# A change to a kernel

A Trainium2 kernel in raw Bass. Each change is traced through the code before it is run; then its result is given, and at the end why.

## The inputs

From the reference program:

~~~python
kernel_name = 'mk_adaln_d1_jaxref_r4_7e2388'
~~~

The reference program's inputs, by name, type and shape:

~~~text
L0_attn_query: float32 [4, 2048, 256]
L0_attn_Wq: float32 [256, 256]
L0_attn_Wk: float32 [256, 256]
L0_attn_Wv: float32 [256, 256]
L0_attn_Wo: float32 [256, 256]
L0_attn_lambda_q1: float32 [8]
L0_attn_lambda_k1: float32 [8]
L0_attn_lambda_q2: float32 [8]
L0_attn_lambda_k2: float32 [8]
L0_attn_subln_w: float32 [16]
L0_ffn_weight: float32 [256, 256]
L0_c: float32 [4, 256]
L0_wmod: float32 [256, 1536]
~~~

## The kernel

This version passes the check below. Parts that the changes do not touch are left out, as marked.

~~~python
from contextlib import ExitStack
import numpy as np
import concourse.bass as bass
from concourse import mybir
ALU = mybir.AluOpType
ACT = mybir.ActivationFunctionType
AX = mybir.AxisListType
F32 = mybir.dt.float32
BF16 = mybir.dt.bfloat16
P = 128
def wait_alone(eng, sem, value, passed):
    eng.wait_ge(sem, value)
    eng.sem_inc(passed, 1)
class Chain:
    def __init__(self, eng, sem, start, passed=None):
        self.eng, self.sem, self.start, self.count, self.passed = eng, sem, start, 0, passed
    def then(self, instruction):
        self.count += 1
        instruction.then_inc(self.sem, 1)
        self.eng.wait_ge(self.sem, self.start + self.count)
        if self.passed:
            self.eng.sem_inc(self.passed, 1)
def adaln_diff_attention(nc, x, wqT, wkT, wvT, woT, lq1, lk1, lq2, lk2, subln, wfT, cT, wmod, out):
    B, T, E = x.shape
    HD = lq1.shape[0]
    VD = 2 * HD
    NH = E // VD
    NS = 2 * NH
    NG = NS // 4
    CH = 512
    NC = T // CH
    NB = T // P
    BPC = CH // P
    EC = E // P
    PAIRS = 2
    SLOTS = 3
    PRING = 4
    LAG = 2
    VW = 32
    PARTS = 3
    UNITS = NC * NB
    BODY = 2 * UNITS
    SEGS = 2 * NC
    GP = NG // 2
    assert GP == NC
    QK_ROWS = [(0, 0), (0, 1), (1, 0), (1, 1), (0, 2), (2, 0)]
    KQ = HD * len(QK_ROWS)
    KS_ROWS = 64
    BOX = NC + 1
    HEADROOM = 20.0
    MAX_SLACK = 80.0
    MAX_SIZE = 256.0
    LAMBDA_INIT = float(0.8 - 0.6 * np.exp(-0.3 * 12))
    SCALING = float(np.float32(HD ** -0.5))
    EPS = 1e-5
    A_STEPS, E_STEPS = 8, 6
    STEP_UNITS = [NB * (n // 2) + (9, 13)[n % 2] for n in range(A_STEPS + E_STEPS)]
    M_STEPS = 8 + 1 + NC
    M_GROUPS = {3: [0, 1, 2], 4: [3, 4, 5], 5: [6, 7, 8], 6: [9, 10, 11]}
    M_UNITS = {NB * s + 10 + k: i for s, steps in M_GROUPS.items() for k, i in enumerate(steps)} | {NB * 6 + 14: 12}
    S_LINKS, E_LINKS, P_LINKS = 7, 6, 4
    M_LINKS = 2 + 4 + 8 + 1 + P_LINKS * NC
    GROUP_LOADS = 2 * 2 * len(QK_ROWS) + 2 + 1
    ROW_LOADS = 2 * 2 * len(QK_ROWS)
    EXACT_LOADS = (NG + 1) * ROW_LOADS + 1 + 2
    A_STORES = 4 + NG
    DMA = 16
    q_scr = nc.dram_tensor("q_scr", [B, PARTS, E, T], BF16, kind="Internal").ap()
    k_scr = nc.dram_tensor("k_scr", [B, PARTS, E, T], BF16, kind="Internal").ap()
    v_scr = nc.dram_tensor("v_scr", [B, NG, P, NB, 2 * VW], F32, kind="Internal").ap()
    m_scr = nc.dram_tensor("m_scr", [B, PARTS, NS, T], BF16, kind="Internal").ap()
    attn_scr = nc.dram_tensor("attn_scr", [B, E, T], F32, kind="Internal").ap()
    mod_scr = nc.dram_tensor("mod_scr", [B, 6, E], F32, kind="Internal").ap()
    with ExitStack() as ctx:
        def sb(name, shape, dt=F32):
            return ctx.enter_context(nc.sbuf_tensor(name, shape, dt))
        def sem(name):
            return ctx.enter_context(nc.semaphore(name))
# ... lines 79 to 88 left out
        gate_sign = sb("gate_sign", [B, E])
        w_sum = sb("w_sum", [P, 1])
        w_scale = sb("w_scale", [P, 1])
        w_half = sb("w_half", [P, 2])
        w_low = sb("w_low", [P, EC, E])
        lam_in = sb("lam_in", [P, 4, HD])
        lam_prod = sb("lam_prod", [P, 2, HD])
        lam_sum = sb("lam_sum", [P, 2])
        lam_exp = sb("lam_exp", [P, 2])
        coef = sb("coef", [P, 1])
        subln_sb = sb("subln_sb", [2 * 32, VD])
        keys = [sb(f"keys{i}", [P, PAIRS, T], BF16) for i in range(2)]
        queries = [sb(f"queries{i}", [P, PAIRS, T], BF16) for i in range(2)]
        values = [sb(f"values{i}", [P, NB, 2, VW]) for i in range(2)]
        probs = sb("probs", [P, PRING, PAIRS, 2, CH])
        seg_t = sb("seg_t", [P, CH // 32, 32])
        seg_r = sb("seg_r", [P, CH // 32])
        seg_rc = sb("seg_rc", [P, CH // 32])
        seg_w = sb("seg_w", [P, CH // 32, VD])
# ... lines 108 to 146 left out
        m_size = sb("m_size", [P, 4, EC])
        m_slack = sb("m_slack", [P, NB * NS])
        m_crit = sb("m_crit", [P, 3])
        m_worst = sb("m_worst", [1, 1])
        m_flag = sb("m_flag", [1, 1], mybir.dt.int32)
        m_cols = sb("m_cols", [P, NB, NS])
        m_rows = w_low[0:NS, :, :].rearrange("p c f -> p (c f)")
        m_parts = wmod_sb[0:NS, :, :].rearrange("p c f -> p (c f)").bitcast(BF16).rearrange("p (i t) -> p i t", i=PARTS)
        ps = ctx.enter_context(nc.psum_tensor("ps", [P, 8, 512], F32))
        slots = [ps[:, 2 * s:2 * s + 2, :] for s in range(SLOTS)]
        pv = ps[:, 6, :]
        aux = ps[:, 7, :]
        sp_passed, pool_passed, pe_passed, dve_passed = (sem(f"{e}_passed") for e in ("sp", "pool", "pe", "dve"))
        consts_set = sem("consts_set")
        ident_set = sem("ident_set")
        weights_loaded = sem("weights_loaded")
        small_loaded = sem("small_loaded")
        c_exp_done = sem("c_exp_done")
        start_chain = sem("start_chain")
        silu_done = sem("silu_done")
        mod_product = sem("mod_product")
# ... lines 168 to 213 left out
        m_stored = sem("m_stored")
        group_loaded = [sem(f"group_loaded{i}") for i in range(2)]
        scores_ready = sem("scores_ready")
        exp_done = sem("exp_done")
        pv_done = sem("pv_done")
        pv_read = sem("pv_read")
        s_chain = sem("s_chain")
# ... lines 221 to 227 left out
        def _(sp):
# ... lines 229 to 238 left out
            def inside(value, most, why):
                return nc.s_assert_within(value, 0, most, skip_runtime_bounds_check_because=why)
            def a_load(b, tc):
                sp.dma_start(a_x[:, :, :], x[bass.ds(b, 1), bass.ds(tc * CH, CH), :].rearrange("o (n p) e -> p (o n) e", p=P)).then_inc(a_loaded, DMA)
            def a_columns(b):
                for c in range(EC):
                    sp.dma_start(a_cols[:, :, c], mod_scr[bass.ds(b, 1), 0:2, c * P:(c + 1) * P].rearrange("o k p -> p (o k)"), allow_slow_non_contiguous=True).then_inc(a_cols_loaded, DMA)
            def a_store_qk(job, b, tc, i):
                wait_alone(sp, a_split, (job + 1) * 4 + i + 1, sp_passed)
                dst = (q_scr, k_scr)[i // 2]
                c = i % 2
                sp.dma_start(dst[bass.ds(b, 1), :, c * P:(c + 1) * P, bass.ds(tc * CH, CH)].rearrange("o s p t -> p (o s) t"),
                             a_parts[:, i, :, :]).then_inc(a_stored, DMA)
            def a_store_v(job, b, tc):
                sp.wait_ge(a_evacuated, (job + 1) * A_STEPS)
                for g in range(NG):
                    sp.dma_start(v_scr[bass.ds(b, 1), g, :, bass.ds(tc * BPC, BPC), :].rearrange("o p n w -> p (o n) w"),
                                 a_v[:, g, :, :, :].rearrange("p n h w -> p n (h w)")).then_inc(a_stored, DMA)
            def a_wait(jobs):
                wait_alone(sp, a_stored, (jobs + 1) * A_STORES * DMA, sp_passed)
            def e_loads(b, tc):
                for c in range(EC):
                    sp.dma_start(e_attn[:, c, :], attn_scr[bass.ds(b, 1), c * P:(c + 1) * P, bass.ds(tc * CH, CH)].rearrange("o p t -> p (o t)")).then_inc(e_loaded, DMA)
                sp.dma_start(e_x[:, :, :], x[bass.ds(b, 1), bass.ds(tc * CH, CH), :].rearrange("o (n p) e -> p (o n) e", p=P)).then_inc(e_loaded, DMA)
            def e_modulation(b):
                for c in range(EC):
                    sp.dma_start(e_cols[:, :, c], mod_scr[bass.ds(b, 1), 3:5, c * P:(c + 1) * P].rearrange("o k p -> p (o k)"), allow_slow_non_contiguous=True).then_inc(e_mod_loaded, DMA)
                for i, kind in enumerate((2, 5)):
                    sp.dma_start(e_gate[:, i, :], mod_scr[bass.ds(b, 1), kind, :].broadcast_to([P, E])).then_inc(e_mod_loaded, DMA)
            def e_store(job, b, tc):
                sp.wait_ge(e_evacuated, (job + 1) * E_STEPS)
                sp.dma_start(out[bass.ds(b, 1), bass.ds(tc * CH, CH), :].rearrange("o (n p) e -> p (o n) e", p=P), e_y[:, :, :]).then_inc(e_stored, DMA)
            def rows_of(b, g, buf, loaded):
                for half in range(2):
                    for r, (qp, kp) in enumerate(QK_ROWS):
                        at = 64 * half + HD * r
                        for tile, scr, part in ((queries[buf], q_scr, qp), (keys[buf], k_scr, kp)):
                            src = scr[bass.ds(b, 1), part, bass.ds(g * 4 * HD + half * 2 * HD, 2 * HD), :]
                            sp.dma_start(tile[at:at + HD, :, :], src.rearrange("o (s d) t -> d (o s) t", d=HD)).then_inc(loaded, DMA)
            def group_rows(b, g, buf):
                rows_of(b, g, buf, group_loaded[buf])
                src = v_scr[bass.ds(b, 1), bass.ds(g, 1), :, :, :]
                sp.dma_start(values[buf][:, :, :, :].rearrange("p n h w -> p n (h w)"),
                             src.rearrange("o u p n w -> p (o u n) w")).then_inc(group_loaded[buf], DMA)
            def maxima_rows(b, g, buf, loaded):
                for half in range(2):
                    at = 64 * half + KQ
                    src = m_scr[bass.ds(b, 1), :, bass.ds(g * 4 + half * 2, 2), :]
                    sp.dma_start(queries[buf][at:at + PARTS, :, :], src.rearrange("o i s t -> (o i) s t")).then_inc(loaded, DMA)
            def group_maxima(b, g, buf):
                maxima_rows(b, g, buf, group_loaded[buf])
            def m_store(b, done, value, stored):
                wait_alone(sp, done, value, sp_passed)
                sp.dma_start(m_scr[bass.ds(b, 1), :, :, :].rearrange("o i s t -> s (o i) t"), m_parts[:, :, :]).then_inc(stored, DMA)
# ... lines 293 to 308 left out
            group_maxima(0, 0, 0)
            exact_runs = sp.alloc_register("sp_exact_runs")
            sp.reg_mov(exact_runs, 0)
            with sp.Fori(0, B) as b:
                wait_alone(sp, m_flag_set, b + 1, sp_passed)
                exact = sp.value_load(m_flag[0:1, 0:1], min_val=0, max_val=1)
                with sp.If(exact > 0):
                    runs = sp.snap(exact_runs, min_val=0, max_val=B - 1)
                    wait_alone(sp, group_loaded[0], (b * GP + 1) * (GROUP_LOADS * DMA), sp_passed)
                    with sp.Fori(0, NG) as g:
                        rows_of(b, g, 0, m_rows_loaded)
                        wait_alone(sp, m_scores, (runs * NG + g + 1) * (4 * NB), sp_passed)
                    rows_of(b, 0, 0, m_rows_loaded)
                    m_store(b, exact_done, runs + 1, m_rows_loaded)
# ... lines 323 to 326 left out
                with sp.Fori(0, GP) as gp:
                    body = b * GP + gp
                    ejob = (body + (B - 1) * GP) % (B * GP)
                    after, before = (b + 1) % B, (b + B - 1) % B
                    group_rows(b, gp * 2 + 1, 1)
# ... lines 332 to 336 left out
                    for s in range(SEGS):
# ... lines 338 to 344 left out
                        if s == 6:
                            with sp.If(b < B - 1):
                                with sp.If(gp == GP - 1):
                                    m_store(after, m_done, b + 2, m_stored)
                                    sp.wait_ge(m_stored, (b + 2) * DMA)
                                    group_maxima(after, 0, 0)
                        if s == 7:
                            with sp.If(b > 0):
                                e_store(ejob, before, gp)
                            with sp.If(b < B - 1):
                                with sp.If(gp < GP - 1):
                                    a_load(after, inside(gp + 1, NC - 1, "inside If(gp < GP - 1)"))
                            with sp.If(b < B - 2):
                                with sp.If(gp == GP - 1):
                                    a_columns((b + 2) % B)
                                    a_load((b + 2) % B, 0)
                        sp.wait_ge(seg_done, body * SEGS + s + 1)
                        sp.dma_start(attn_scr[bass.ds(b, 1), bass.ds((gp * 2 + s // NC) * 32, 32), (s % NC) * CH:(s % NC + 1) * CH].rearrange("o p t -> p (o t)"),
                                     seg_o[:, :]).then_inc(seg_stored, DMA)
                        if s == NC:
                            with sp.If(gp < GP - 1):
                                sp.wait_ge(pv_done, body * BODY + UNITS)
                                g = inside(gp * 2 + 2, NG - 1, "inside If(gp < GP - 1)")
                                group_rows(b, g, 0)
                                group_maxima(b, g, 0)
                            with sp.If(b < B - 1):
                                a_wait(body + NC + 1)
                                with sp.If(gp == GP - 1):
                                    sp.wait_ge(pv_done, body * BODY + UNITS)
                                    group_rows(after, 0, 0)
                wait_alone(sp, seg_stored, (b + 1) * (GP * SEGS * DMA), sp_passed)
            e_modulation(B - 1)
            e_loads(B - 1, 0)
            with sp.Fori(0, NC) as tc:
                with sp.If(tc < NC - 1):
                    sp.wait_ge(e_evacuated, ((B - 1) * NC + tc) * E_STEPS + 2)
                    e_loads(B - 1, inside(tc + 1, NC - 1, "inside If(tc < NC - 1)"))
                e_store((B - 1) * NC + tc, B - 1, tc)
            sp.wait_ge(e_stored, (B * NC + 1) * DMA)
        @block.gpsimd
        def _(pool):
# ... lines 386 to 389 left out
            nc.gpsimd.affine_select(out=ident[:, :], in_=ident[:, :], compare_op=ALU.not_equal, fill=1.0, base=0,
                                    pattern=[[-1, P]], channel_multiplier=1).then_inc(ident_set, 1)
            for buf in range(2):
                nc.gpsimd.memset(keys[buf][:, :, :], 1.0).then_inc(consts_set, 1)
                nc.gpsimd.memset(queries[buf][:, :, :], 0.0).then_inc(consts_set, 1)
            nc.gpsimd.memset(head_mask[:, :], 1.0).then_inc(ident_set, 1)
            pool.wait_ge(ident_set, 3)
# ... lines 397 to 404 left out
            def a_power(job):
                pool.wait_ge(a_var, job + 1)
                nc.gpsimd.tensor_tensor(a_rstd[:, :], a_ve[:, :], neg_half[:, 0:BPC], ALU.pow).then_inc(a_rstd_done, 1)
            def a_split_parts(job, i):
                src = a_qk[:, i, :]
                link = Chain(pool, a_pool_chain, (job - NC) * 12 + i * 3, pool_passed)
                wait_alone(pool, a_evacuated, job * A_STEPS + 3 + i, pool_passed)
                if i == 0:
                    wait_alone(pool, a_stored, (job + 1) * A_STORES * DMA, pool_passed)
                link.then(nc.gpsimd.tensor_copy(a_parts[:, i, 0, :], src))
                link.then(nc.gpsimd.tensor_tensor(a_rest[:, :], src, a_parts[:, i, 0, :], ALU.subtract))
                link.then(nc.gpsimd.tensor_copy(a_parts[:, i, 1, :], a_rest[:, :]))
                nc.gpsimd.tensor_tensor(a_parts[:, i, 2, :], a_rest[:, :], a_parts[:, i, 1, :], ALU.subtract).then_inc(a_split, 1)
                wait_alone(pool, a_split, (job + 1) * 4 + i + 1, pool_passed)
            def a_split_with_scalar(job, i):
                src = a_qk[:, i, :]
                wait_alone(pool, a_head, job * 4 + i + 1, pool_passed)
                nc.gpsimd.tensor_tensor(a_rest[:, :], src, a_parts[:, i, 0, :], ALU.subtract).then_inc(a_rest_done, 1)
                wait_alone(pool, a_middle, job * 4 + i + 1, pool_passed)
                nc.gpsimd.tensor_tensor(a_parts[:, i, 2, :], a_rest[:, :], a_parts[:, i, 1, :], ALU.subtract).then_inc(a_split, 1)
                wait_alone(pool, a_split, (job + 1) * 4 + i + 1, pool_passed)
            def e_power(job):
                pool.wait_ge(e_var, job + 1)
                nc.gpsimd.tensor_tensor(e_rstd[:, :], e_ve[:, :], neg_half[:, 0:BPC], ALU.pow).then_inc(e_rstd_done, 1)
# ... lines 429 to 434 left out
            with pool.Fori(0, B) as b:
                with pool.Fori(0, GP) as gp:
                    body = b * GP + gp
                    ejob = (body + (B - 1) * GP) % (B * GP)
                    with pool.If(b < B - 1):
                        a_power(body + NC)
# ... lines 441 to 449 left out
                        nc.gpsimd.tensor_tensor(seg_rs[:, :], seg_ms[:, :], neg_half[0:64, :], ALU.pow).then_inc(seg_rs_done, 1)
            with pool.Fori(0, NC) as tc:
                e_power((B - 1) * NC + tc)
        @block.scalar
        def _(act):
            act.wait_ge(small_loaded, 6 * DMA)
            nc.scalar.activation(c_exp[:, :, :], c_sb[:, :, :], ACT.Exp, scale=-1.0).then_inc(c_exp_done, 1)
            act.wait_ge(lam_sum_done, 1)
            nc.scalar.activation(lam_exp[:, :], lam_sum[:, :], ACT.Exp).then_inc(lam_exp_done, 1)
            with act.Fori(0, NC) as tc:
                for i in range(4):
                    act.wait_ge(a_evacuated, tc * A_STEPS + 3 + i)
                    if i == 0:
                        act.wait_ge(a_stored, (tc + 1) * A_STORES * DMA)
                    nc.scalar.activation(a_parts[:, i, 0, :], a_qk[:, i, :], ACT.Copy).then_inc(a_head, 1)
                    act.wait_ge(a_rest_done, tc * 4 + i + 1)
                    nc.scalar.activation(a_parts[:, i, 1, :], a_rest[:, :], ACT.Copy).then_inc(a_middle, 1)
            with act.Fori(0, B * GP) as body:
                for n in range(2 * BODY):
                    u = n // PAIRS
                    act.wait_ge(scores_ready, body * (2 * BODY) + n + 1)
                    if n % PAIRS == 0 and u >= PRING:
                        act.wait_ge(pv_done, body * BODY + u - PRING + 1)
                    nc.scalar.activation(probs[:, u % PRING, n % PAIRS, :, :], slots[n % SLOTS], ACT.Exp).then_inc(exp_done, 1)
        @block.tensor
        def _(pe):
            pe.wait_ge(weights_loaded, 6 * DMA)
            pe.wait_ge(silu_done, 1)
            for k in range(3):
                for c in range(EC):
                    last = nc.tensor.matmul(ps[0:B, k, :], silu[:, c, :], wmod_sb[:, c, k * 512:(k + 1) * 512], start=(c == 0), stop=(c == EC - 1))
            last.then_inc(mod_product, 1)
            pe.wait_ge(w_sum_done, 1)
            pe.wait_ge(consts_set, 8)
            nc.tensor.matmul(ps[:, 3, 0:1], ones[:, :], w_sum[:, :], start=True, stop=True).then_inc(w_total, 1)
            pe.wait_ge(ident_set, 2)
            pe.wait_ge(setup_done, 1)
            def transposes(src, c, bank):
                for n in range(BPC):
                    last = nc.tensor.transpose(bank[:, n * P:(n + 1) * P], src[:, n, c * P:(c + 1) * P], ident[:, :])
                return last
            def token_products(hT, w, n0, bank):
                for n in range(n0, n0 + 2):
                    for c in range(EC):
                        last = nc.tensor.matmul(bank[:, (n - n0) * E:(n - n0 + 1) * E], hT[:, c, n * P:(n + 1) * P], w[:, c, :],
                                                start=(c == 0), stop=(c == EC - 1))
                return last
            def a_step(job, i, banks=(aux, aux)):
                bank = banks[i % 2]
                if i == 0:
                    pe.wait_ge(a_normed, job + 1)
                elif i <= 2 or banks[0] is banks[1]:
                    pe.wait_ge(a_evacuated, job * A_STEPS + i)
                else:
                    pe.wait_ge(a_evacuated, job * A_STEPS + i - 1)
                if i < 2:
                    last = transposes(normed, i, bank)
                elif i < 6:
                    w = (wq, wk)[(i - 2) // 2]
                    f = (i - 2) % 2
                    for c in range(EC):
                        last = nc.tensor.matmul(bank, w[:, c, f * P:(f + 1) * P], a_hT[:, c, :], start=(c == 0), stop=(c == EC - 1))
                else:
                    last = token_products(a_hT, wv, (i - 6) * 2, bank)
                last.then_inc(a_product, 1)
            def e_step(job, i, banks=(aux, aux)):
                bank = banks[i % 2]
                behind = 0 if banks[0] is banks[1] else 1
                if i == 0:
                    pe.wait_ge(e_loaded, (job + 1) * 3 * DMA)
                    pe.wait_ge(e_open, job + 1)
                elif i == 4:
                    pe.wait_ge(e_evacuated, job * E_STEPS + 4)
                elif i > behind:
                    pe.wait_ge(e_evacuated, job * E_STEPS + i - behind)
                if i < 2:
                    last = token_products(e_attn, wo, i * 2, bank)
                elif i < 4:
                    pe.wait_ge(e_normed, job + 1)
                    last = transposes(normed, i - 2, bank)
                else:
                    last = token_products(e_hT, wf, (i - 4) * 2, bank)
                last.then_inc(e_product, 1)
            def m_transposes(k):
                for n in range(BPC):
                    last = nc.tensor.transpose(aux[0:NS, n * P:(n + 1) * P], m_cols[:, k * BPC + n, :], ident[:, :])
                return last
            def m_step(m, i):
                if i == 0:
                    pe.wait_ge(m_open, m + 1)
                if i < 8:
                    for blk in (2 * i, 2 * i + 1):
                        for c in range(EC):
                            at = (blk % 2) * (NS * BOX) + c * (NS // EC) * BOX
                            for sign in range(2):
                                last = nc.tensor.matmul(aux[:, at:at + (NS // EC) * BOX], q_sign[:, c, sign, blk * P:(blk + 1) * P],
                                                        box_w[:, c, sign, :, :].rearrange("p h k -> p (h k)"), start=(sign == 0), stop=(sign == 1))
                elif i == 8:
                    pe.wait_ge(m_crit_done, m + 1)
                    last = nc.tensor.transpose(aux[0:1, 0:P], m_crit[:, 0:1], ident[:, :])
                else:
                    last = m_transposes(i - 9)
                last.then_inc(m_product, 1)
            def scores(body, u, n):
                buf, tc, blk = u // UNITS, u // NB % NC, u % NB
                if n >= SLOTS:
                    pe.wait_ge(exp_done, body * (2 * BODY) + n - SLOTS + 1)
                for half in range(2):
                    at = 64 * half
                    last = nc.tensor.matmul(slots[n % SLOTS][:, half, :], keys[buf][at:at + KS_ROWS, n % PAIRS, blk * P:(blk + 1) * P],
                                            queries[buf][at:at + KS_ROWS, n % PAIRS, tc * CH:(tc + 1) * CH], start=True, stop=True)
                last.then_inc(scores_ready, 1)
            def weighted(body, u):
                buf, blk, seg = u // UNITS, u % NB, u // NB
                if blk == 0:
                    pe.wait_ge(pv_read, body * SEGS + seg + 1)
                pe.wait_ge(exp_done, body * (2 * BODY) + PAIRS * (u + 1))
                for pair in range(PAIRS):
                    for half in range(2):
                        j = 32 * (2 * pair + half)
                        last = nc.tensor.matmul(pv[j:j + VW, :], values[buf][:, blk, half, :], probs[:, u % PRING, pair, half, :],
                                                start=(blk == 0), stop=(blk == NB - 1))
                last.then_inc(pv_done, 1)
            with pe.Fori(0, NC) as tc:
                for i in range(A_STEPS):
                    a_step(tc, i, (aux, pv))
                pe.wait_ge(a_evacuated, tc * A_STEPS + A_STEPS - 1)
            pe.wait_ge(a_evacuated, NC * A_STEPS)
            for i in range(M_STEPS):
                if i > 0:
                    pe.wait_ge(m_evacuated, i)
                m_step(0, i)
            exact_runs = pe.alloc_register("pe_exact_runs")
            pe.reg_mov(exact_runs, 0)
            with pe.Fori(0, B) as b:
                wait_alone(pe, m_flag_set, b + 1, pe_passed)
                exact = pe.value_load(m_flag[0:1, 0:1], min_val=0, max_val=1)
                with pe.If(exact > 0):
                    runs = pe.snap(exact_runs, min_val=0, max_val=B - 1)
                    wait_alone(pe, m_evacuated, (b + 1) * M_STEPS, pe_passed)
                    wait_alone(pe, pv_read, b * (GP * SEGS) + 1, pe_passed)
                    with pe.Fori(0, NG) as g:
                        pe.wait_ge(m_rows_loaded, (runs * EXACT_LOADS + (g + 1) * ROW_LOADS) * DMA)
                        for n in range(4 * NB):
                            head, blk = n // NB, n % NB
                            pair, at = head // 2, 64 * (head % 2)
                            pe.wait_ge(m_reduced, (runs * NG + g) * (4 * NB) + n + 1)
                            for k in range(NC):
                                last = nc.tensor.matmul(ps[:, 4 * (n % 2) + k, :], queries[0][at:at + KQ, pair, blk * P:(blk + 1) * P],
                                                        keys[0][at:at + KQ, pair, k * CH:(k + 1) * CH], start=True, stop=True)
                            last.then_inc(m_scores, 1)
                    wait_alone(pe, m_reduced, (runs + 1) * NG * (4 * NB) + 2, pe_passed)
                    for k in range(NC):
                        if k > 0:
                            pe.wait_ge(exact_evacuated, runs * NC + k)
                        m_transposes(k).then_inc(exact_product, 1)
                    wait_alone(pe, exact_evacuated, (runs + 1) * NC, pe_passed)
                    wait_alone(pe, m_rows_loaded, (runs + 1) * (EXACT_LOADS * DMA), pe_passed)
                    pe.reg_add(exact_runs, exact_runs, 1)
                with pe.Fori(0, GP) as gp:
                    body = b * GP + gp
                    ejob = (body + (B - 1) * GP) % (B * GP)
                    for u in range(BODY + LAG):
                        if u < BODY:
                            if u % UNITS == 0:
                                buf = u // UNITS
                                pe.wait_ge(group_loaded[buf], (body + 1) * (GROUP_LOADS * DMA))
                            for n in (PAIRS * u, PAIRS * u + 1):
                                scores(body, u, n)
                        if u >= LAG:
                            weighted(body, u - LAG)
                        if u in M_UNITS:
                            i = M_UNITS[u]
                            with pe.If(b < B - 1):
                                with pe.If(gp == GP - 1):
                                    if i > 0:
                                        pe.wait_ge(m_evacuated, (b + 1) * M_STEPS + i)
                                    if i in (0, 3):
                                        pe.wait_ge(a_evacuated, (body + NC) * A_STEPS + (7 if i == 0 else 8))
                                    if i in (3, 6, 9, 12):
                                        with pe.If(b > 0):
                                            pe.wait_ge(e_evacuated, ejob * E_STEPS + {3: 1, 6: 3, 9: 5, 12: 6}[i])
                                    m_step(b + 1, i)
                        if u in STEP_UNITS:
                            i = STEP_UNITS.index(u)
                            if i % 2 == 1 and i // 2 in M_GROUPS:
                                with pe.If(b < B - 1):
                                    with pe.If(gp == GP - 1):
                                        pe.wait_ge(m_evacuated, (b + 1) * M_STEPS + M_GROUPS[i // 2][-1] + 1)
                            if i < A_STEPS:
                                with pe.If(b < B - 1):
                                    a_step(body + NC, i)
                            elif i < A_STEPS + E_STEPS:
                                with pe.If(b > 0):
                                    e_step(ejob, i - A_STEPS)
            with pe.Fori(0, NC) as tc:
                for i in range(E_STEPS):
                    e_step((B - 1) * NC + tc, i, (aux, pv))
        @block.vector
        def _(dve):
            V = nc.vector
            link = Chain(dve, start_chain, 0)
            dve.wait_ge(c_exp_done, 1)
            link.then(V.tensor_scalar(c_exp[:, :, :], c_exp[:, :, :], 1.0, None, ALU.add))
            link.then(V.reciprocal(c_exp[:, :, :], c_exp[:, :, :]))
            V.tensor_tensor(silu[:, :, :], c_sb[:, :, :], c_exp[:, :, :], ALU.mult).then_inc(silu_done, 1)
            lam4 = lam_in[:, :, :].rearrange("p (i j) d -> p i j d", j=2)
            link.then(V.tensor_tensor(lam_prod[:, :, :], lam4[:, :, 0, :], lam4[:, :, 1, :], ALU.mult))
            V.tensor_reduce(lam_sum[:, :], lam_prod[:, :, :], axis=AX.X, op=ALU.add).then_inc(lam_sum_done, 1)
            dve.wait_ge(weights_loaded, 6 * DMA)
            V.tensor_reduce(w_sum[:, :], wf[:, :, :], axis=AX.XY, op=ALU.add, apply_absolute_value=True).then_inc(w_sum_done, 1)
# ... lines 661 to 675 left out
            V.tensor_scalar(w_half[:, 0:1], w_scale[:, :], 0.5, None, ALU.mult)
            link.then(V.tensor_scalar(w_half[:, 1:2], w_scale[:, :], -0.5, None, ALU.mult))
            V.tensor_scalar(w_low[:, :, :], wf[:, :, :], w_half[:, 1:2], w_scale[:, :], ALU.is_lt, ALU.mult)
            link.then(V.tensor_scalar(wf[:, :, :], wf[:, :, :], w_half[:, 0:1], w_scale[:, :], ALU.is_gt, ALU.mult))
            link.then(V.tensor_tensor(wf[:, :, :], wf[:, :, :], w_low[:, :, :], ALU.subtract))
            V.memset(e_open_t[:, :], 0.0).then_inc(pv_read, 1)
            link.then(V.memset(seg_r[:, :], 0.0))
            V.memset(seg_rc[:, :], 0.0).then_inc(m_reduced, 2)
            V.memset(m_worst[:, :], 0.0).then_inc(a_split, 4)
            V.memset(seg_ss[:, :], 0.0).then_inc(a_stored, A_STORES * DMA)
            V.memset(m_size[:, 0, :], 0.0).then_inc(e_stored, DMA)
            V.memset(stats[:, 0, :], 0.0).then_inc(setup_done, 1)
            dve.wait_ge(setup_done, 1)
            def norm(link, src, ve, rstd, var_sem, rstd_sem, job, done):
                for n in range(BPC):
                    last = V.bn_stats(stats[:, n, :], src[:, n, :])
                link.then(last)
                dve.sem_inc(dve_passed, 1)
                for n in range(BPC):
# ... lines 695 to 701 left out
            def a_norm(job):
                dve.wait_ge(a_loaded, (job + 1) * DMA)
                norm(Chain(dve, a_chain, job * 2), a_x, a_ve, a_rstd, a_var, a_rstd_done, job, a_normed)
            def a_bounds(job, i, tc):
                c = i % 2
                wait_alone(dve, a_evacuated, job * A_STEPS + 3 + i, dve_passed)
                src, at = a_qk[:, i, :], bass.ds(tc, 1)
                if i < 2:
                    for sign, op in enumerate((ALU.max, ALU.min)):
                        V.tensor_scalar(q_sign[:, c, sign, bass.ds(tc * CH, CH)], src, 0.0, None, op)
                    last = V.tensor_reduce(a_qabs[:, c, at], src, axis=AX.X, op=ALU.max, apply_absolute_value=True)
                else:
                    V.tensor_reduce(box[:, c, 0, at], src, axis=AX.X, op=ALU.max)
                    V.tensor_reduce(box[:, c, 1, at], src, axis=AX.X, op=ALU.min)
                    last = V.tensor_reduce(a_sum[:, c, at], src, axis=AX.X, op=ALU.add)
                last.then_inc(a_bounded, 1)
                wait_alone(dve, a_bounded, job * 4 + i + 1, dve_passed)
            def a_evacuate(job, i, m, tc, banks=(aux, aux)):
# ... lines 720 to 729 left out
                elif i < 6:
                    last = V.tensor_scalar(a_qk[:, i - 2, :], bank, SCALING if i < 4 else 1.0, None, ALU.mult)
                else:
                    for n in range(2):
                        last = V.tensor_copy(a_v[:, :, (i - 6) * 2 + n, :, 0:VD], bank[:, n * E:(n + 1) * E].rearrange("p (g h d) -> p g h d", g=NG, h=2))
# ... lines 735 to 737 left out
            def e_evacuate(job, i, m, banks=(aux, aux)):
# ... lines 739 to 749 left out
                if i in (2, 3):
                    V.tensor_scalar(e_hT[:, i - 2, :], bank, e_cols[:, 1, i - 2:i - 1], e_cols[:, 0, i - 2:i - 1], ALU.mult, ALU.add).then_inc(e_evacuated, 1)
                    return
                gate, base, dst = (0, e_x, e_x2) if i < 2 else (1, e_x2, e_y)
                link.then(V.tensor_tensor(e_tmp[:, :, :], two, e_gate[:, gate:gate + 1, :].broadcast_to([P, 2, E]), ALU.mult))
                V.tensor_tensor(dst[:, n0:n0 + 2, :], e_tmp[:, :, :], base[:, n0:n0 + 2, :], ALU.add).then_inc(e_evacuated, 1)
                wait_alone(dve, e_evacuated, job * E_STEPS + i + 1, dve_passed)
                if i == 1:
                    norm(link, e_x2, e_ve, e_rstd, e_var, e_rstd_done, job, e_normed)
            def segment(body, s):
                NQ = CH // 32
                link = Chain(dve, s_chain, (body * SEGS + s) * S_LINKS)
                if s:
                    wait_alone(dve, seg_stored, (body * SEGS + s) * DMA, dve_passed)
                else:
                    with dve.If(body > 0):
                        wait_alone(dve, seg_stored, body * (SEGS * DMA), dve_passed)
                dve.wait_ge(pv_done, body * BODY + (s + 1) * NB)
                V.transpose(seg_t[:, :, :].rearrange("p c d -> p (c d)"), pv).then_inc(pv_read, 1)
                dve.wait_ge(pv_read, body * SEGS + s + 2)
                link.then(V.reciprocal(seg_r[:, :], seg_t[:, :, VD]))
                link.then(V.tensor_scalar(seg_rc[:, :], seg_r[:, :], coef[:, 0:1], None, ALU.mult))
                link.then(V.tensor_tensor(seg_w[:, :, :], seg_t[:, :, 0:VD], seg_rc[:, :].rearrange("p (c o) -> p c o", o=1).broadcast_to([P, NQ, VD]), ALU.mult))
                link.then(V.tensor_copy(seg_w2[:, :, :], seg_w[64:128, :, :]))
                link.then(V.tensor_tensor(seg_d[:, :, :], seg_w[0:64, :, :], seg_w2[:, :, :], ALU.add))
                link.then(V.tensor_tensor(seg_sq[:, :, :], seg_d[:, :, :], seg_d[:, :, :], ALU.mult))
                link.then(V.tensor_reduce(seg_ss[0:64, :], seg_sq[:, :, :], axis=AX.X, op=ALU.add))
# ... lines 777 to 787 left out
            HH = NS // EC
            def m_prepare(m):
# ... lines 790 to 804 left out
                link.then(V.tensor_reduce(m_crit[:, 1:2], m_size[:, 0, :], axis=AX.X, op=ALU.max))
                return link
            def m_evacuate(link, m, i):
                wait_alone(dve, m_product, m * M_STEPS + i + 1, dve_passed)
# ... lines 809 to 817 left out
                elif i == 8:
                    V.tensor_reduce(m_worst[:, :], aux[0:1, 0:P], axis=AX.X, op=ALU.max).then_inc(m_evacuated, 1)
                    wait_alone(dve, m_evacuated, m * M_STEPS + 9, dve_passed)
                    V.tensor_scalar(m_flag[:, :], m_worst[:, :], MAX_SLACK, None, ALU.is_gt).then_inc(m_flag_set, 1)
                else:
                    V.tensor_scalar(m_rows, aux[0:NS, :], -1.0, HEADROOM, ALU.mult, ALU.add).then_inc(m_evacuated, 1)
                    wait_alone(dve, m_evacuated, m * M_STEPS + i + 1, dve_passed)
# ... lines 825 to 827 left out
            def maxima_parts(link, k):
                at = slice(k * CH, (k + 1) * CH)
                link.then(V.tensor_copy(m_parts[:, 0, at], m_rows))
                link.then(V.tensor_tensor(m_rows, m_rows, m_parts[:, 0, at], ALU.subtract))
                link.then(V.tensor_copy(m_parts[:, 1, at], m_rows))
                link.then(V.tensor_tensor(m_parts[:, 2, at], m_rows, m_parts[:, 1, at], ALU.subtract))
            a_norm(0)
            with dve.Fori(0, NC) as tc:
# ... lines 836 to 842 left out
            for i in range(M_STEPS):
                m_evacuate(link, 0, i)
            assert link.count == M_LINKS, link.count
            exact_runs = dve.alloc_register("dve_exact_runs")
            dve.reg_mov(exact_runs, 0)
            with dve.Fori(0, B) as b:
                wait_alone(dve, m_flag_set, b + 1, dve_passed)
                exact = dve.value_load(m_flag[0:1, 0:1], min_val=0, max_val=1)
                with dve.If(exact > 0):
                    runs = dve.snap(exact_runs, min_val=0, max_val=B - 1)
                    with dve.Fori(0, NG) as g:
                        for n in range(4 * NB):
                            head, blk = n // NB, n % NB
                            shead = 2 * (head % 2) + head // 2
                            wait_alone(dve, m_scores, (runs * NG + g) * (4 * NB) + n + 1, dve_passed)
                            V.tensor_reduce(m_cols[:, blk, bass.ds(g * 4 + shead, 1)], ps[:, 4 * (n % 2):4 * (n % 2) + 4, :], axis=AX.XY, op=ALU.max).then_inc(m_reduced, 1)
                    link = Chain(dve, exact_chain, runs * (P_LINKS * NC), dve_passed)
                    wait_alone(dve, m_stored, (b + 1) * DMA, dve_passed)
# ... lines 861 to 867 left out
                    dve.reg_add(exact_runs, exact_runs, 1)
                with dve.Fori(0, GP) as gp:
                    body = b * GP + gp
                    ejob = (body + (B - 1) * GP) % (B * GP)
                    with dve.If(b < B - 1):
                        a_norm(body + NC)
                    for s in range(SEGS):
                        if s == 3:
                            with dve.If(b < B - 1):
                                with dve.If(gp == GP - 1):
                                    link = m_prepare(b + 1)
                        for i in (2 * s, 2 * s + 1):
# ... lines 880 to 882 left out
                            elif i < A_STEPS + E_STEPS:
                                with dve.If(b > 0):
                                    e_evacuate(ejob, i - A_STEPS, b - 1)
                            if i % 2 == 0 and s in M_GROUPS:
                                with dve.If(b < B - 1):
                                    with dve.If(gp == GP - 1):
                                        if s == 6:
                                            wait_alone(dve, m_stored, (b + 1) * DMA, dve_passed)
                                        for k in M_GROUPS[s]:
                                            m_evacuate(link, b + 1, k)
                            if i == 13:
                                with dve.If(b < B - 1):
                                    with dve.If(gp == GP - 1):
                                        m_evacuate(link, b + 1, M_STEPS - 1)
                        segment(body, s)
# ... lines 898 to 900 left out
_OUTS = [((4, 2048, 256), "float32")]
def kernel(**inputs):
# ... lines 903 to 915 left out
    for name, a in laid:
        a = np.ascontiguousarray(a)
        arrays[f"in_{name}_dram"] = a
        args.append(nc.dram_tensor(f"in_{name}_dram", a.shape, mybir.dt.from_np(a.dtype), kind="ExternalInput").ap())
    for i, (shape, dtype) in enumerate(_OUTS):
        args.append(nc.dram_tensor(f"out_{i}_dram", shape, mybir.dt.from_np(np.dtype(dtype)), kind="ExternalOutput").ap())
# ... lines 922 to 925 left out
~~~

## The check

Each version is built for the chip and then run in the instruction-level simulator with its race detector on. The run must end, and the outputs must be finite and agree with the reference within bounds. A version can fail by a data race, a semaphore race, a deadlock, NaN or inf, wrong values, a read of memory that it has not written, or a refusal by the build. The simulator fills memory that was never written with NaN and refuses most reads of bytes that still belong to an earlier tile.

## Change 1, to the kernel above

~~~diff
--- before.py
+++ after.py
@@ -95,6 +95,7 @@
         lam_prod = sb("lam_prod", [P, 2, HD])
         lam_sum = sb("lam_sum", [P, 2])
         lam_exp = sb("lam_exp", [P, 2])
+        act_open = sb("act_open", [P, 2])
         coef = sb("coef", [P, 1])
         subln_sb = sb("subln_sb", [2 * 32, VD])
         keys = [sb(f"keys{i}", [P, PAIRS, T], BF16) for i in range(2)]
@@ -155,6 +156,9 @@
         ps = ctx.enter_context(nc.psum_tensor("ps", [P, 8, 512], F32))
         slots = [ps[:, 2 * s:2 * s + 2, :] for s in range(SLOTS)]
         pv = ps[:, 6, :]
+        def slot_of(n):
+            assert 2 * BODY % SLOTS == 1
+            return n % SLOTS if n < 2 * BODY - 1 else 1
         aux = ps[:, 7, :]
         sp_passed, pool_passed, pe_passed, dve_passed = (sem(f"{e}_passed") for e in ("sp", "pool", "pe", "dve"))
         consts_set = sem("consts_set")
@@ -363,14 +367,14 @@
                                      seg_o[:, :]).then_inc(seg_stored, DMA)
                         if s == NC:
                             with sp.If(gp < GP - 1):
-                                sp.wait_ge(pv_done, body * BODY + UNITS)
+                                sp.wait_ge(pv_done, PRING + body * BODY + UNITS)
                                 g = inside(gp * 2 + 2, NG - 1, "inside If(gp < GP - 1)")
                                 group_rows(b, g, 0)
                                 group_maxima(b, g, 0)
                             with sp.If(b < B - 1):
                                 a_wait(body + NC + 1)
                                 with sp.If(gp == GP - 1):
-                                    sp.wait_ge(pv_done, body * BODY + UNITS)
+                                    sp.wait_ge(pv_done, PRING + body * BODY + UNITS)
                                     group_rows(after, 0, 0)
                 wait_alone(sp, seg_stored, (b + 1) * (GP * SEGS * DMA), sp_passed)
             e_modulation(B - 1)
@@ -456,6 +460,7 @@
             nc.scalar.activation(c_exp[:, :, :], c_sb[:, :, :], ACT.Exp, scale=-1.0).then_inc(c_exp_done, 1)
             act.wait_ge(lam_sum_done, 1)
             nc.scalar.activation(lam_exp[:, :], lam_sum[:, :], ACT.Exp).then_inc(lam_exp_done, 1)
+            nc.scalar.activation(act_open[:, :], lam_sum[:, :], ACT.Exp).then_inc(exp_done, SLOTS)
             with act.Fori(0, NC) as tc:
                 for i in range(4):
                     act.wait_ge(a_evacuated, tc * A_STEPS + 3 + i)
@@ -468,9 +473,9 @@
                 for n in range(2 * BODY):
                     u = n // PAIRS
                     act.wait_ge(scores_ready, body * (2 * BODY) + n + 1)
-                    if n % PAIRS == 0 and u >= PRING:
-                        act.wait_ge(pv_done, body * BODY + u - PRING + 1)
-                    nc.scalar.activation(probs[:, u % PRING, n % PAIRS, :, :], slots[n % SLOTS], ACT.Exp).then_inc(exp_done, 1)
+                    if n % PAIRS == 0:
+                        act.wait_ge(pv_done, body * BODY + u + 1)
+                    nc.scalar.activation(probs[:, u % PRING, n % PAIRS, :, :], slots[slot_of(n)], ACT.Exp).then_inc(exp_done, 1)
         @block.tensor
         def _(pe):
             pe.wait_ge(weights_loaded, 6 * DMA)
@@ -552,18 +557,17 @@
                 last.then_inc(m_product, 1)
             def scores(body, u, n):
                 buf, tc, blk = u // UNITS, u // NB % NC, u % NB
-                if n >= SLOTS:
-                    pe.wait_ge(exp_done, body * (2 * BODY) + n - SLOTS + 1)
+                pe.wait_ge(exp_done, body * (2 * BODY) + n + 1 + (n in (1, 2 * BODY - 1)))
                 for half in range(2):
                     at = 64 * half
-                    last = nc.tensor.matmul(slots[n % SLOTS][:, half, :], keys[buf][at:at + KS_ROWS, n % PAIRS, blk * P:(blk + 1) * P],
+                    last = nc.tensor.matmul(slots[slot_of(n)][:, half, :], keys[buf][at:at + KS_ROWS, n % PAIRS, blk * P:(blk + 1) * P],
                                             queries[buf][at:at + KS_ROWS, n % PAIRS, tc * CH:(tc + 1) * CH], start=True, stop=True)
                 last.then_inc(scores_ready, 1)
             def weighted(body, u):
                 buf, blk, seg = u // UNITS, u % NB, u // NB
                 if blk == 0:
                     pe.wait_ge(pv_read, body * SEGS + seg + 1)
-                pe.wait_ge(exp_done, body * (2 * BODY) + PAIRS * (u + 1))
+                pe.wait_ge(exp_done, SLOTS + body * (2 * BODY) + PAIRS * (u + 1))
                 for pair in range(PAIRS):
                     for half in range(2):
                         j = 32 * (2 * pair + half)
@@ -581,10 +585,16 @@
                 m_step(0, i)
             exact_runs = pe.alloc_register("pe_exact_runs")
             pe.reg_mov(exact_runs, 0)
+            behind = pe.alloc_register("pe_behind")
+            pe.reg_mov(behind, 0)
             with pe.Fori(0, B) as b:
                 wait_alone(pe, m_flag_set, b + 1, pe_passed)
                 exact = pe.value_load(m_flag[0:1, 0:1], min_val=0, max_val=1)
                 with pe.If(exact > 0):
+                    with pe.If(b > 0):
+                        for u in range(BODY - LAG, BODY):
+                            weighted(b * GP - 1, u)
+                        pe.reg_mov(behind, 0)
                     runs = pe.snap(exact_runs, min_val=0, max_val=B - 1)
                     wait_alone(pe, m_evacuated, (b + 1) * M_STEPS, pe_passed)
                     wait_alone(pe, pv_read, b * (GP * SEGS) + 1, pe_passed)
@@ -609,15 +619,17 @@
                 with pe.Fori(0, GP) as gp:
                     body = b * GP + gp
                     ejob = (body + (B - 1) * GP) % (B * GP)
-                    for u in range(BODY + LAG):
-                        if u < BODY:
-                            if u % UNITS == 0:
-                                buf = u // UNITS
-                                pe.wait_ge(group_loaded[buf], (body + 1) * (GROUP_LOADS * DMA))
-                            for n in (PAIRS * u, PAIRS * u + 1):
-                                scores(body, u, n)
+                    for u in range(BODY):
+                        if u % UNITS == 0:
+                            buf = u // UNITS
+                            pe.wait_ge(group_loaded[buf], (body + 1) * (GROUP_LOADS * DMA))
+                        for n in (PAIRS * u, PAIRS * u + 1):
+                            scores(body, u, n)
                         if u >= LAG:
                             weighted(body, u - LAG)
+                        else:
+                            with pe.If(pe.snap(behind, min_val=0, max_val=1) > 0):
+                                weighted(body - 1, BODY - LAG + u)
                         if u in M_UNITS:
                             i = M_UNITS[u]
                             with pe.If(b < B - 1):
@@ -642,6 +654,9 @@
                             elif i < A_STEPS + E_STEPS:
                                 with pe.If(b > 0):
                                     e_step(ejob, i - A_STEPS)
+                    pe.reg_mov(behind, 1)
+            for u in range(BODY - LAG, BODY):
+                weighted(B * GP - 1, u)
             with pe.Fori(0, NC) as tc:
                 for i in range(E_STEPS):
                     e_step((B - 1) * NC + tc, i, (aux, pv))
@@ -682,6 +697,7 @@
             link.then(V.memset(seg_r[:, :], 0.0))
             V.memset(seg_rc[:, :], 0.0).then_inc(m_reduced, 2)
             V.memset(m_worst[:, :], 0.0).then_inc(a_split, 4)
+            V.memset(seg_t[:, :, :], 0.0).then_inc(pv_done, PRING)
             V.memset(seg_ss[:, :], 0.0).then_inc(a_stored, A_STORES * DMA)
             V.memset(m_size[:, 0, :], 0.0).then_inc(e_stored, DMA)
             V.memset(stats[:, 0, :], 0.0).then_inc(setup_done, 1)
@@ -764,7 +780,7 @@
                 else:
                     with dve.If(body > 0):
                         wait_alone(dve, seg_stored, body * (SEGS * DMA), dve_passed)
-                dve.wait_ge(pv_done, body * BODY + (s + 1) * NB)
+                dve.wait_ge(pv_done, PRING + body * BODY + (s + 1) * NB)
                 V.transpose(seg_t[:, :, :].rearrange("p c d -> p (c d)"), pv).then_inc(pv_read, 1)
                 dve.wait_ge(pv_read, body * SEGS + s + 2)
                 link.then(V.reciprocal(seg_r[:, :], seg_t[:, :, VD]))
~~~

### Trace

1. Hunks in order.
- `act_open`, an SBUF tensor `[P, 2]`: 8 bytes per partition.
- `slot_of(n)`: maps n to a score slot (two banks each, banks 0-5); n = 255 goes to slot 1.
- SP: two `pv_done` waits gain `PRING`.
- ACT setup: an Exp of `lam_sum` into `act_open`, adding 3 to `exp_done`.
- ACT loop: the `pv_done` wait is unconditional for even n, at `body * BODY + u + 1`; the slot comes from `slot_of`.
- PE `scores`: an `exp_done` wait on every n, with one extra at n = 1 and 255.
- PE `weighted`: its wait gains `SLOTS`.
- PE: a register `behind`; a flush of units 126 and 127 in the exact branch.
- PE loop: `BODY` trips instead of `BODY + LAG`; the last two weighted units of a body move into u = 0 and 1 of the next body; a final flush follows.
- DVE: a memset of `seg_t` adding 4 to `pv_done`; the wait in `segment` gains `PRING`.

2. Sizes. T = 2048 gives NC = 4, NB = 16, UNITS = 64, BODY = 128, SEGS = 8. GP = NC gives NG = 8. B = 4, so there are 16 bodies. 2 * BODY = 256 and 256 % 3 = 1, so the assert holds. The end of a body uses slots 252:0, 253:1, 254:2, 255:1; the next uses 0:0, 1:1, 2:2.

3. Does each score write wait for the exp that last read its slot? With G = body*256 + n, completion of exp G takes `exp_done` to 3 + G + 1. For ordinary n the last user is G-3, needing G+1, which is the wait. For n = 255 the last user is 253 = G-2, needing G+2; the extra one supplies it. For n = 1 the last user is the previous 255 = G-2; again the extra one. For n = 0 and n = 2 the last users are 252 and 254, both G-4; the wait is one stricter than needed. For body 0, n = 0, 1, 2 wait for 1, 3, 3, which the opening 3 meets; n = 3 waits for 4, exp 0. No slot is overwritten early.

4. Does the probs ring hold? `pv_done` is 4 plus the weighted count. ACT at unit u waits for a count of body*128 + u - 3, which is weighted(u-4) complete. Unit 4 of body 0 waits for 5: weighted 0. Unit 0 of the next body waits for old unit 124, unit 2 for old 126, unit 3 for old 127. 128 % 4 = 0, so ring places agree across bodies. `weighted` at u waits for 3 + body*256 + 2(u+1), both exps of that unit.

5. Can the boundary lock up? At u = 127 PE needs exp 253 for n = 255. ACT's exp 252 needs weighted 122, and PE has issued through 124 by then. In the next body, n = 0 needs exp 253 and n = 1 needs exp 255; exps 254 and 255 need weighted 123. Then weighted 126 waits only for exp 253. At u = 1, n = 2 needs exp 255 and n = 3 needs new exp 0, which needs old weighted 124 and score 0. Weighted 127 follows. At u = 2 `weighted(body, 0)` waits for `pv_read` at body*8 + 1, the previous segment 7's read of bank 6, and that needs only weighted 127. The order runs through.

6. PE now crosses `pe.wait_ge(group_loaded[buf], (body + 1) * (GROUP_LOADS * DMA))` before weighted 126 and 127. Does that load depend on segment 7? Within a batch, `group_rows(b, g, 0)` and `group_maxima(b, g, 0)` are issued at s == NC, after weighted 63. Across batches the rows are issued at s = 4 and the maxima at s = 6 before SP's wait for segment 6; the last M step is PE unit 110, and DVE takes it at i = 13, ahead of segment 6. The flag for the next batch is set at M step 8, in s = 5. None needs unit 126. Unit 9, the first with an a_step, comes after weighted 127, so DVE's later `a_norm` is no obstacle either. SP lines 338-344 are left out and not guessed at.

7. Weighted 126 and 127 read `values[1]` later than before. Could the next `group_rows(b, gp * 2 + 1, 1)` overwrite it? SP reaches it only after `sp.wait_ge(seg_done, body * SEGS + s + 1)` at s = 7, which follows `segment`'s wait for 4 + body*128 + 128. All weighted units have completed; the load is safe. `values[0]` is reloaded after 4 + body*128 + 64, weighted 63; the keys' score matmuls precede those on PE, whose matmuls complete in program order by the Trainium skill's TensorE page.

8. Exact branch. It writes all eight banks. For b > 0 the flush runs `weighted(b * GP - 1, 126..127)`; its last wait covers every exp, so the slots have been read, and `pv_read` at b*32 + 1 covers segment 7's read of bank 6. Without the flush that wait would hang; the flush precedes it. `behind` becomes 0, so u = 0 and 1 do not repeat the units. With b = 0, `behind` is already 0.

9. Register handling: each test takes a fresh `pe.snap(behind, ...)`, and `reg_mov(behind, 1)` ends each body, so no stale value is used. Inside `e_step`, `behind` is assigned locally and does not touch the register. At body = 0, `weighted(body - 1, ...)` is skipped; its wait totals would be 3 - 256 + 254 = 1 and 3, not negative. Units 126 and 127 have blk 14 and 15, so no `pv_read` wait with body - 1 is made.

10. Opening increments. Can DVE's 4 on `pv_done` mix with PE's? PE waits for `setup_done`, raised by a later DVE memset; the Trainium skill gives VectorE a strict FIFO queue, and weighted 0 additionally needs exps that followed ACT's wait for `pv_done` >= 1, which only DVE can meet. `exp_done` is raised by ACT alone. ACT's first waits of 1 to 4 are met by the memset. `seg_t` is next written after DVE's own wait for at least 20, so the memset is ordered before the transpose.

11. New operands: ACT reads `lam_sum` after `lam_sum_done` and writes `act_open`, which nobody reads. No printed line rewrites `lam_sum`; lines 661-675 are left out. The memset is fp32 in SBUF. The space sum cannot be formed, but `act_open` itself is only 8 bytes per partition.

12. Final tail: after body 15 PE flushes 126 and 127, which closes DVE's last segment. `e_step` with banks (aux, pv) then writes bank 6 at i = 1; its step 0 waits for `e_loaded`, issued by SP after `seg_stored` for all segments, so segment 7 has read the bank. Dropped trips u = 128, 129 held no step: the largest scheduled unit is 110.

13. Weighing: every printed wait on the two shifted semaphores carries its offset, and the late units are issued before anything that waits for them. The riskiest access is the second use of slot 1 at n = 255 and its reuse at next n = 1, closed by `+ (n in (1, 2 * BODY - 1))`. What stays open is an unseen wait on `pv_done` in omitted lines. The forecast is that it passes.

Verdict before the run: it passes the check (chance of passing: 88 in 100).

### Result

The version passed the check.

## Why change 1 passed

A near version failed with a data race:

~~~text
PsumBankConflict: PSUM bank conflict (core 0): PE WRITE(ps) and the earlier Activation READ(ps) both use PSUM bank 0, partitions 0-31, and nothing orders them: the earlier instruction is Activation instruction #291 and engine PE is only synchronized with Activation instructions through #289.
Prior Instruction I-2873 : ACT Activation wait:S[scores_ready]>=R[Activation_tmp_2870] out=[dt.float32@probs_set+7168:[[8192, 128], [1, 1024]]] in=[dt.float32@ps_set:[[4096, 128], [1, 1024]], 0, 1, 0] func=ActivationFunctionType.Exp  update:S[exp_done]++1
[cut]
~~~

From that version to this one:

~~~diff
--- before.py
+++ after.py
@@ -157,4 +157,7 @@
         slots = [ps[:, 2 * s:2 * s + 2, :] for s in range(SLOTS)]
         pv = ps[:, 6, :]
+        def slot_of(n):
+            assert 2 * BODY % SLOTS == 1
+            return n % SLOTS if n < 2 * BODY - 1 else 1
         aux = ps[:, 7, :]
         sp_passed, pool_passed, pe_passed, dve_passed = (sem(f"{e}_passed") for e in ("sp", "pool", "pe", "dve"))
@@ -473,5 +476,5 @@
                     if n % PAIRS == 0:
                         act.wait_ge(pv_done, body * BODY + u + 1)
-                    nc.scalar.activation(probs[:, u % PRING, n % PAIRS, :, :], slots[n % SLOTS], ACT.Exp).then_inc(exp_done, 1)
+                    nc.scalar.activation(probs[:, u % PRING, n % PAIRS, :, :], slots[slot_of(n)], ACT.Exp).then_inc(exp_done, 1)
         @block.tensor
         def _(pe):
@@ -555,8 +558,8 @@
             def scores(body, u, n):
                 buf, tc, blk = u // UNITS, u // NB % NC, u % NB
-                pe.wait_ge(exp_done, body * (2 * BODY) + n + 1)
+                pe.wait_ge(exp_done, body * (2 * BODY) + n + 1 + (n in (1, 2 * BODY - 1)))
                 for half in range(2):
                     at = 64 * half
-                    last = nc.tensor.matmul(slots[n % SLOTS][:, half, :], keys[buf][at:at + KS_ROWS, n % PAIRS, blk * P:(blk + 1) * P],
+                    last = nc.tensor.matmul(slots[slot_of(n)][:, half, :], keys[buf][at:at + KS_ROWS, n % PAIRS, blk * P:(blk + 1) * P],
                                             queries[buf][at:at + KS_ROWS, n % PAIRS, tc * CH:(tc + 1) * CH], start=True, stop=True)
                 last.then_inc(scores_ready, 1)
~~~

The place that could most easily break is the change of body in the score slots. 2 * BODY = 256 and 256 % 3 = 1, so with plain `n % SLOTS` both n = 255 and the next n = 0 use slot 0. The near version's wait for that n = 0, `body * (2 * BODY) + n + 1`, is met after exp 253, since `exp_done` opens at 3; exp 255 may still be reading slot 0.

The message fits exactly. ACT runs 3 setup activations and 4 * 8 in its first loop, so n = 255 is its activation 36 + 255 = 291 and n = 253 is 289. The read starts at `ps` offset 0, and `probs` offset 7168 is unit 127, pair 1.

Here `slot_of(255)` is 1. The next n = 0 follows n = 252 in slot 0, and its wait for exp 253 suffices. Slot 1 passes from 253 to 255 to the next 1, two exps apart, and `+ (n in (1, 2 * BODY - 1))` supplies the extra count both times.

The deciding rule, that a matmul may write a quadrant (32 partitions) of a bank only after ACT's read of that quadrant of the bank has completed, comes from the message and the Trainium skill's PSUM page.

On a chip. No chip run of this version is shown, and a pass in the simulator leaves that open.

The trace in hindsight. The forecast was right. Step 3 decided it: it traced the last user of each slot over the change of body, and step 13 named slot 1's second use and the added count, which the near version lacks.

Step 5 has one false phrase: segment 7's read "needs only weighted 127". `segment` also waits for `seg_stored` at `(body * SEGS + s) * DMA`, the stores of all earlier segments; these do not depend on units 126 or 127, so the boundary still runs.

Steps 6 and 11 leave lines 338-344 and 661-675 open, and step 13 unseen `pv_done` waits; the pass settles these for the simulated run.

To carry over. When a ring of slots is carried across loop bodies without draining, check whether the trip count divides by the ring size, and at the seam count each slot's real last reader against the semaphore value waited for.
